# A change to a kernel

A Trainium2 kernel in raw Bass. Each change is traced through the code before it is run; then its result is given, and at the end why.

## The inputs

From the reference program:

~~~python
kernel_name = 'mk_recurrent_d2_jaxref_r8_7d2e1e'
~~~

The reference program's inputs, by name, type and shape:

~~~text
L0_attn_Z: float32 [8, 512, 128]
L0_attn_in_proj_w: float32 [512, 128]
L0_attn_conv_w: float32 [256, 4]
L0_attn_conv_b: float32 [256]
L0_attn_x_proj_w: float32 [40, 256]
L0_attn_dt_proj_w: float32 [256, 8]
L0_attn_dt_proj_b: float32 [256]
L0_attn_A_log: float32 [256, 16]
L0_attn_D: float32 [256]
L0_attn_out_proj_w: float32 [128, 256]
L0_attn_mlp_w1: float32 [512, 128]
L0_attn_mlp_b1: float32 [512]
L0_attn_mlp_w2: float32 [128, 512]
L0_attn_mlp_b2: float32 [128]
L0_attn_norm1_w: float32 [128]
L0_ffn_Wg: float32 [128, 24]
L0_ffn_W1: float32 [24, 128, 512]
L0_ffn_b1: float32 [24, 512]
L0_ffn_W2: float32 [24, 512, 128]
L0_ffn_b2: float32 [24, 128]
L0_ffn_ln_hid_w: float32 [4, 512]
L0_ffn_ln_hid_b: float32 [4, 512]
L0_ffn_ln_out_w: float32 [128]
L0_ffn_ln_out_b: float32 [128]
L1_attn_gamma: float32 [128]
L1_attn_w_qkv: float32 [3072, 128]
L1_attn_w_out: float32 [128, 1024]
L1_ffn_wg: float32 [128, 128]
L1_ffn_we: float32 [128, 128, 128]
~~~

## The kernel

This version passes the check below. Parts that the changes do not touch are left out, as marked.

~~~python
from contextlib import ExitStack
import numpy as np
import concourse.bass as bass
from concourse import mybir
F32 = mybir.dt.float32
BF16 = mybir.dt.bfloat16
U32 = mybir.dt.uint32
ALU = mybir.AluOpType
ACT = mybir.ActivationFunctionType
AX_X = mybir.AxisListType.X
P = 128
B, L, D = 8, 512, 128
N_TOK = B * L
NT = N_TOK // P
TB = L // P
DI, DS, DTR, KC = 256, 16, 8, 4
HALF = DI // P
# ... lines 18 to 20 left out
HG, E0, C0, HID = 4, 24, 86, 512
CP = 96
ROWS0 = HG * CP
CK = ROWS0 // P
# ... lines 25 to 29 left out
        self.eng, self.sem, self.n = eng, sem, 0
# ... lines 31 to 35 left out
class Scope:
    def __init__(self, nc, ctx, tag):
        self.nc, self.ctx, self.tag = nc, ctx, tag
    def sb(self, name, shape, dt=F32):
        return self.ctx.enter_context(self.nc.sbuf_tensor(f"{self.tag}_{name}", shape, dt))
    def ps(self, name, shape, dt=F32):
        return self.ctx.enter_context(self.nc.psum_tensor(f"{self.tag}_{name}", shape, dt))
    def sem(self, name):
        return self.ctx.enter_context(self.nc.semaphore(f"{self.tag}_{name}"))
# ... lines 45 to 47 left out
    def sb(self, name, shape, dt=F32):
        per_row = int(np.prod(shape[1:]))
        words = -(-per_row * mybir.dt.size(dt) // 4)
        part = self.buf[0:shape[0], self.used:self.used + words]
        self.used += words
        assert self.used <= self.buf.shape[1], name
        if dt is not F32:
            part = part.bitcast(dt)[:, 0:per_row]
        dims = "abcd"[:len(shape) - 1]
        return part.rearrange(f"p ({' '.join(dims)}) -> p {' '.join(dims)}", **dict(zip(dims, shape[1:])))
def bcast(ap, n):
    return ap.unsqueeze(2).broadcast_to([ap.shape[0], ap.shape[1], n])
def front_stage(nc, w, src_dram, xn_dram, x_rows, xn_rows, xnT, xT, z, pt, routing, early, late):
    with ExitStack() as ctx:
# ... lines 62 to 88 left out
        def on_vector(n):
            b, e = divmod(n, 4)
            return e < HALF and 2 * b + e > TB * 2
# ... lines 92 to 96 left out
        def _(sp):
# ... lines 98 to 114 left out
        def _(dve):
# ... lines 116 to 140 left out
            for _ in routing.vector(dve):
                pass
            for n in vector_products:
                b, e = divmod(n, 4)
                k = order.index(n)
# ... lines 146 to 157 left out
        def tensor_steps(pe):
            pe.wait_ge(folded, KC)
            for k, n in enumerate(order):
                b, e = divmod(n, 4)
                to = pj[:, k % 3, :]
                if k >= 3:
                    last_use = order[k - 3]
                    if on_vector(last_use):
                        pe.wait_ge(convolved, vector_products.index(last_use) + 1)
                    else:
                        pe.wait_ge(activated, scalar_products.index(last_use) + 1)
                if on_vector(n):
                    last = nc.tensor.matmul(to, w["in_T"][:, e * P:(e + 1) * P],
                                            xnT[:, b, KC - 1:KC - 1 + L], start=True, stop=True)
                elif e < HALF:
                    for tap in range(KC):
                        last = nc.tensor.matmul(to, taps[:, tap, e * P:(e + 1) * P],
                                                xnT[:, b, tap:tap + L], start=(tap == 0), stop=(tap == KC - 1))
                else:
                    for q in range(2):
                        at = KC - 1 + (2 * (e - HALF) + q) * P
                        last = nc.tensor.matmul(to[:, q * DI:(q + 1) * DI], xnT[:, b, at:at + P],
                                                w["in_T"][:, DI:2 * DI], start=True, stop=True)
                last.then_inc(product, 1)
                yield
        def scalar_steps(act):
            def silu_convolved(n):
                b, e = divmod(n, 4)
                y = xT[:, e, b * L:(b + 1) * L]
                act.wait_ge(convolved, vector_products.index(n) + 1)
                nc.scalar.activation(y, y, ACT.Silu, bias=w["conv_b"][:, e:e + 1]).then_inc(activated_late, 1)
            waiting = []
            for k, n in enumerate(order):
                b, e = divmod(n, 4)
                if on_vector(n):
                    waiting.append(n)
                else:
                    act.wait_ge(product, k + 1)
                    if e < HALF:
                        nc.scalar.activation(xT[:, e, b * L:(b + 1) * L], pj[:, k % 3, :], ACT.Silu,
                                             bias=w["conv_b"][:, e:e + 1]).then_inc(activated, 1)
                    else:
                        t = b * TB + 2 * (e - HALF)
# ... lines 201 to 208 left out
        def _(pe):
            pe.wait_ge(ident_in, 16)
            for g in range(B + 1):
                if g < B:
# ... lines 213 to 215 left out
                    for j in range(TB):
                        last = nc.tensor.transpose(pt[:, g % 2, j * P:(j + 1) * P], xn_rows[:, g * TB + j, :],
                                                   w["ident"])
                    last.then_inc(turned, 1)
# ... lines 220 to 224 left out
            side_by_side(tensor_steps(pe), routing.tensor(pe))
        @block.scalar
        def _(act):
            for g in range(B + 2):
# ... lines 229 to 237 left out
                if g >= 2:
                    act.wait_ge(turned, g - 1)
                    nc.scalar.activation(xnT[:, g - 2, KC - 1:PAD], pt[:, (g - 2) % 2, :],
                                         ACT.Copy).then_inc(evacuated, 1)
            act.wait_ge(early_in, 16 * (len(early) - 1))
            side_by_side(scalar_steps(act), routing.scalar(act))
def side_by_side(main, beside):
    for _ in main:
        next(beside, None)
    for _ in beside:
        pass
UNIT_SLOTS = 4
WIDE_FROM, WIDE_TO = 26, 42
# ... lines 251 to 256 stand in the diff
    RS = 4
    with ExitStack() as ctx:
        s = Scope(nc, ctx, "sc")
        negA = spare.sb("negA", [P, 2, DS])
        bc3 = s.sb("bc3", [96, 2, L], BF16)
        diagD = spare.sb("diagD", [P, HALF, P])
        dtr = s.sb("dtr", [DTR, L])
        dt = s.sb("dt", [P, 2, 2, L])
        u = s.sb("u", [P, 2, 2, L])
        lost = spare.sb("lost", [P, L])
        logs = s.sb("logs", [P, 2, L])
        rest = logs[0:96, 0, :]
# ... lines 269 to 274 stand in the diff
        chain = s.sem("chain")
        a_chain = s.sem("a_chain")
        exp_A = s.sem("exp_A")
        neg_A = s.sem("neg_A")
# ... lines 279 to 286 left out
        dt_product = s.sem("dt_product")
        mag_read = s.sem("mag_read")
        ln_ready = s.sem("ln_ready")
        dt_done = s.sem("dt_done")
# ... lines 291 to 296 stand in the diff
        diag_D = s.sem("diag_D")
        gated = s.sem("gated")
        y_turned = s.sem("y_turned")
# ... lines 300 to 313 stand in the diff
                act.wait_ge(xp_ready, b + 1)
                if b:
                    act.wait_ge(dt_product, 2 * b)
                nc.scalar.activation(dtr[:, :], p_x[96:96 + DTR, :], ACT.Copy).then_inc(dr_copied, 1)
# ... lines 318 to 324 stand in the diff
                nc.scalar.activation(mid, rest, ACT.Copy)
                nc.scalar.activation(bc3[32:64, b % 2, :], rest[32:64, :], ACT.Copy).then_inc(mid_copied, 1)
            def softplus_logs(b, h):
                n = 2 * b + h
# ... lines 329 to 331 left out
                    act.wait_ge(u_ready, n)
                nc.scalar.activation(dt[:, b % 2, h, :], p_x[:, :], ACT.Relu, bias=w["dt_b"][:, h:h + 1])
                nc.scalar.activation(lost[:, :], p_x[:, :], ACT.Abs, bias=w["dt_b"][:, h:h + 1]).then_inc(mag_read, 1)
                act.wait_ge(mag_read, n + 1)
# ... lines 336 to 341 stand in the diff
            nc.scalar.preload_act_table_set("natural_log_exp_and_others")
            nc.scalar.activation(negA[:, :, :], w["A_log"][:, :, :], ACT.Exp).then_inc(exp_A, 1)
            copy_dt_rank(0)
            copy_hi(0)
# ... lines 346 to 350 left out
            def decays(i, h):
                b, q = divmod(i, PAIRS)
# ... lines 353 to 355 left out
                if m >= 4:
                    act.wait_ge(scanned, m - 3)
# ... lines 358 to 364 left out
            for i in range(STEPS):
                b, q = divmod(i, PAIRS)
                if i + 1 < STEPS:
                    decays(i + 1, 0)
                if b + 1 < B and q == 0:
                    copy_hi(b + 1)
                if b + 1 < B and q == 1:
                    copy_mid(b + 1)
                yield
# ... lines 374 to 379 stand in the diff
                        softplus_logs(b + 1, 0)
                    if q == 4:
                        softplus_logs(b + 1, 1)
                if b and q in (5, 6):
                    take_yT(b - 1, q - 5)
                if b + 2 < B and q == 7:
                    copy_dt_rank(b + 2)
            for h in range(HALF):
                take_yT(B - 1, h)
        def tensor_steps(pe):
            def x_project(b):
# ... lines 391 to 394 left out
                for h in range(HALF):
# ... lines 396 to 398 left out
            def dt_project(b, h):
                n = 2 * b + h
                pe.wait_ge(dr_copied, b + 1)
                if h == 0:
                    pe.wait_ge(bc_read, b + 1)
                else:
# ... lines 405 to 423 stand in the diff
                else:
                    pe.wait_ge(diag_D, 1)
                for t in range(TB):
                    for h in range(HALF):
                        nc.tensor.matmul(p_y[:, t, h * P:(h + 1) * P], xT[:, h, b * L + t * P:b * L + (t + 1) * P],
                                         diagD[:, h, :], start=(t % 2 == 0 and h == 0), stop=False)
            def sum_states(i, j):
                b, q = divmod(i, PAIRS)
# ... lines 432 to 438 stand in the diff
                                               w["ident"], is_transpose=True, start=False,
                                               stop=(q == PAIRS - 1 and h == 1 and j == 1 and t % 2 == 1))
                ins.then_inc(hc_used, 1)
# ... lines 442 to 455 left out
            dt_project(0, 1)
            x_project(1)
            broadcast_b(0, 0)
# ... lines 459 to 466 stand in the diff
                    if q == 3:
                        dt_project(b + 1, 1)
                if b and q in (5, 6):
# ... lines 470 to 473 left out
                if i + 1 < STEPS:
                    broadcast_b(i + 1, 0)
                if i:
# ... lines 477 to 487 stand in the diff
            for h in range(HALF):
                turn_y(B - 1, h)
        def vector_steps(dve):
# ... lines 491 to 494 left out
            for h in range(HALF):
                ins = nc.vector.tensor_scalar(diagD[:, h, :], w["ident"], w["D"][:, h:h + 1], None, ALU.mult)
            ins.then_inc(diag_D, 1)
            def split_rest(b):
                dve.wait_ge(hi_copied, b + 1)
                nc.vector.tensor_tensor(rest, p_x[0:96, :], bc3[:, b % 2, :], ALU.subtract).then_inc(bc_read, 1)
            def split_low(b):
                dve.wait_ge(mid_copied, b + 1)
                nc.vector.tensor_tensor(bc3[64:96, b % 2, :], rest[64:96, :], mid[64:96, :],
# ... lines 504 to 516 left out
                                        ALU.mult).then_inc(u_ready, 1)
            def gate(b):
                dve.wait_ge(hc_used, 2 * PAIRS * (b + 1))
                t = slice(b * TB, (b + 1) * TB)
# ... lines 521 to 543 stand in the diff
            for h in range(HALF):
                softplus(0, h)
            for i in range(STEPS):
                b, q = divmod(i, PAIRS)
                times_b(i, 0)
                if i:
                    times_c(i - 1, 0)
# ... lines 551 to 561 stand in the diff
                    nc.vector.tensor_tensor_scan(st[:, m % RS, :, :].rearrange("p a b -> p (a b)"),
                                                 dA[:, m % 4, :, :].rearrange("p a b -> p (a b)"),
                                                 st[:, m % RS, :, :].rearrange("p a b -> p (a b)"),
                                                 0.0, ALU.mult, ALU.add).then_inc(scanned, 1)
# ... lines 566 to 572 left out
                yield from [None] * (slots(i) - 2)
            times_c(STEPS - 1, 0)
            times_c(STEPS - 1, 1)
            gate(B - 1)
        @block.scalar
        def _(act):
            side_by_side(scalar_steps(act), beside.scalar(act))
# ... lines 580 to 589 stand in the diff
        @block.sync
        def _(sp):
            beside.sync(sp)
def mamba_output_stage(nc, w, yT, xn_rows, s_rows, beside):
    with ExitStack() as ctx:
# ... lines 595 to 620 left out
        beside.s_ready = s_ready
# ... lines 622 to 626 left out
        def _(pe):
            def project(b):
                if b >= 2:
                    pe.wait_ge(o_used, b - 1)
                for j in range(TB):
                    for h in range(HALF):
# ... lines 633 to 681 left out
        def _(act):
# ... lines 683 to 690 left out
            def copy_turned(b):
# ... lines 692 to 694 left out
                nc.scalar.activation(zT[:, b % 2, :], p_t[:, :], ACT.Copy).then_inc(zT_ready, 1)
# ... lines 696 to 713 left out
            for b in range(B):
# ... lines 715 to 722 left out
                if b == MIDDLE + 1:
                    nc.scalar.activation(p_t[:, 0:D], w["norm1"], ACT.Copy).then_inc(norm_copied, 1)
# ... lines 725 to 736 left out
        def _(dve):
# ... lines 738 to 769 left out
            for b in range(B):
                t = tiles(b)
                link(nc.vector.tensor_tensor(s_rows[:, t, :], z[:, t, :],
                                             w["b2"][:, :].unsqueeze(1).broadcast_to([P, TB, D]), ALU.add))
# ... lines 774 to 794 left out
        def _(pool):
            beside.pool(pool)
        @block.sync
        def _(sp):
            beside.sync(sp)
class Routing:
    pass
GT_BATCHES = 3
def gate_rows(GT, t, n=1):
    stripe, at = divmod(t, GT_BATCHES * TB)
    return GT[32 * stripe:32 * stripe + E0, at * P:(at + n) * P]
# ... lines 806 to 808 left out
class Routing0:
    CHUNK = 16
    GAPS = (8, 6, 6, 5)
    def __init__(self, nc, ctx, w, r, xnT, p_n, spare):
# ... lines 813 to 826 left out
        self.A = [spare.sb(f"A{k}", [P, NT, CP], BF16) for k in range(2)]
# ... lines 828 to 833 left out
        self.tabf = s.sb("tabf", [P, CK, E0])
# ... lines 835 to 856 left out
    def tensor(self, pe):
        nc, w, m, acc, p_n, p_t = self.nc, self.w, self.m, self.acc, self.p_n, self.p_t
        TC, NCH, steps = self.CHUNK, self.NCH, self.steps
        yield from [None] * self.GAPS[0]
        pe.wait_ge(self.masks, 1)
        for k in range(2):
            for c in range(NCH):
# ... lines 864 to 873 left out
                if k:
                    total = acc[0][:, steps:steps + 1, :].broadcast_to([P, steps_c, HG * E0])
                    ins = nc.tensor.matmul(out, w["ones"], total, start=False, stop=True)
                ins.then_inc(self.counted, 1)
        yield from [None] * self.GAPS[1]
        pe.wait_ge(self.onehots, 1)
        for h in range(HG):
            for i in range(steps):
                t = i * HG + h
                for k in range(2):
                    for first, end, piece, row in PLACES[h]:
                        ins = nc.tensor.matmul(p_t[row:row + end - first, piece * 2 * E0:(piece + 1) * 2 * E0],
# ... lines 886 to 889 left out
        yield from [None] * self.GAPS[2]
# ... lines 891 to 898 left out
    def scalar(self, act):
        nc = self.nc
        yield from [None] * self.GAPS[3]
# ... lines 902 to 904 left out
        yield from [None] * (sum(self.GAPS[0:3]) - self.GAPS[3])
        for b in range(B):
            act.wait_ge(self.g_turned, b + 1)
            nc.scalar.activation(gate_rows(self.r.GT, b * TB, TB), self.p_l[0:E0, b % 2, :], ACT.Copy).then_inc(
                self.g_copied, 1)
            yield
    def vector(self, dve):
# ... lines 912 to 932 left out
        for k in range(2):
            v.tensor_tensor(m[k][:, :, :], w["iota"][:, 0:E0].unsqueeze(1).broadcast_to([P, NT, E0]),
# ... lines 935 to 956 left out
        for k in range(2):
            link(v.tensor_tensor(A[k][:, :, :], w["iota"][:, 0:CP].unsqueeze(1).broadcast_to([P, NT, CP]),
# ... lines 959 to 965 left out
        for k in range(2):
            ins = v.tensor_tensor(rows[:, k, :].rearrange("p (a b) -> p a b", b=HG),
                                  rows[:, k, :].rearrange("p (a b) -> p a b", b=HG),
                                  w["group_base"][:, 0:HG].unsqueeze(1).broadcast_to([P, steps, HG]), ALU.add)
# ... lines 970 to 978 left out
        pt = self.p_t[:, 0:CK * 2 * E0].rearrange("p (h a c) -> p h a c", h=CK, a=2)
# ... lines 980 to 986 left out
class Moe0Experts:
    TILES = 2
    UNITS = NT // TILES
    AHEAD = 2
    WORDS = 10752
    def __init__(self, nc, ctx, w, r, arena, xn_dram, W1, y1_dram, r_dram, W2, y2_dram, gathered):
# ... lines 993 to 1001 left out
        first, middle, second = (Arena(arena[:, 3 * HID:]) for _ in range(3))
        self.xg = first.sb("xg", [P, 4, CK, D])
        self.xgT = first.sb("xgT", [P, 2, ROWS0])
        self.out1 = first.sb("out1", [P, 2, CK, HID])
# ... lines 1006 to 1008 left out
        self.rg = second.sb("rg", [P, 3, CK, HID])
        self.rT = second.sb("rT", [P, 3, FC * P])
        self.out2 = second.sb("out2", [P, 2, CK, D])
# ... lines 1012 to 1021 left out
        self.scanned = self.u_ready = None
# ... lines 1023 to 1044 left out
    def sync(self, sp):
        for e in range(E0 + 1):
            if e < E0:
                if e >= 3:
                    sp.wait_ge(self.piece_made, (CK + 1) * (e - 2))
                sp.dma_start(self.w1[:, e % 3, :], self.W1[e]).then_inc(self.w1_in[e % 3], 16)
            if e:
                f = e - 1
                sp.wait_ge(self.piece_read, (CK + 1) * (f + 1))
                sp.dma_start(self.y1_dram[f].rearrange("(k p) n -> p k n", p=P),
                             self.out1[:, f % 2, :, :]).then_inc(self.stored1[f % 2], 16)
        sp.wait_ge(self.piece_made, (CK + 1) * E0)
# ... lines 1057 to 1061 left out
        for u in range(self.UNITS):
# ... lines 1063 to 1066 left out
        for e in range(E0):
            if 1 <= e and e + 2 < E0:
                sp.wait_ge(self.product2, CK * e)
# ... lines 1070 to 1075 left out
    def pool(self, pool):
        nc, r = self.nc, self.r
        def gather_x(e):
            if e >= E0:
                return
            if e >= 4:
                pool.wait_ge(self.piece_made, (CK + 1) * (e - 4) + 1)
            for h in range(CK):
# ... lines 1084 to 1096 left out
        def wait_window(i):
            b, q = divmod(i - 1, DS // 2)
            if q in (3, 6):
                pool.wait_ge(self.u_ready, 2 * (b + 1) + (q - 3) // 3 + 1)
            else:
# ... lines 1102 to 1108 stand in the diff
            nc.gpsimd.tensor_tensor(ro, ro, self.w["ln_w"][:, g, :], ALU.mult).then_inc(self.p_chain, 1)
            pool.wait_ge(self.p_chain, u + 1)
            nc.gpsimd.tensor_tensor(ro, ro, self.w["ln_b"][:, g, :], ALU.add).then_inc(self.weighted, 1)
        def gather_r(e):
            if e >= E0:
                return
            if e >= 3:
                pool.wait_ge(self.turned2, CK * (e - 2))
            for h in range(CK):
                nc.gpsimd.indirect_dma_start(
                    out=self.rg[:, e % 3, h, :], out_offset=None, in_=self.r_rows,
                    in_offset=bass.IndirectOffsetOnAxis(ap=r.tab[:, h, e:e + 1], axis=0),
                ).then_inc(self.gathered2[e % 3], 16)
        for e in range(self.AHEAD):
# ... lines 1123 to 1146 stand in the diff
            k = (CK + 1) * e
            if e:
                pe.wait_ge(self.piece_read, k - 1)
            pe.wait_ge(self.gathered1[e % 4], 16 * CK * (e // 4 + 1))
            for g in range(CK):
# ... lines 1152 to 1154 left out
        for e in range(E0):
            for h in range(CK):
                k = (CK + 1) * e + 1 + h
                if h == 0:
                    pe.wait_ge(self.piece_read, (CK + 1) * e + 1)
# ... lines 1160 to 1164 left out
                if h == CK - 1 and e + 1 < E0:
                    turn(e + 1)
                yield
        yield from [None] * UNIT_SLOTS
        for u in range(self.UNITS + 4):
            for slot in range(UNIT_SLOTS):
                t = 2 * u + slot
                if slot < 2 and t < NT:
                    if t < 2:
                        pe.wait_ge(self.piece_read, (CK + 1) * E0 - 1 + t)
# ... lines 1175 to 1185 left out
        yield from [None] * UNIT_SLOTS
        def product(n):
            e, h = divmod(n, CK)
# ... lines 1189 to 1197 left out
        for n in range(E0 * CK):
            e, h = divmod(n, CK)
            if h == 0:
                pe.wait_ge(self.gathered2[e % 3], 16 * CK * (e // 3 + 1))
# ... lines 1202 to 1212 left out
        product(E0 * CK - 1)
    def scalar(self, act):
        nc, bank, ro = self.nc, self.bank, self.ro
        def copy_turned(e):
            k = (CK + 1) * e
            act.wait_ge(self.piece_made, k + 1)
            nc.scalar.activation(self.xgT[:, e % 2, :], bank[:, k % 2, 0:ROWS0], ACT.Copy).then_inc(
                self.piece_read, 1)
        copy_turned(0)
        for e in range(E0):
            if e >= 2:
                act.wait_ge(self.stored1[e % 2], 16 * (e // 2))
            for h in range(CK):
                k = (CK + 1) * e + 1 + h
                act.wait_ge(self.piece_made, k + 1)
                nc.scalar.activation(self.out1[:, e % 2, h, :], bank[:, k % 2, :], ACT.Copy).then_inc(
                    self.piece_read, 1)
                if h == CK - 1 and e + 1 < E0:
                    copy_turned(e + 1)
                yield
        def diagonals(t):
            if t < NT:
                if t >= 2:
                    act.wait_ge(self.biased, t - 1)
                for k in range(2):
                    ins = nc.scalar.activation(self.diag[:, t % 2, k, :], self.w["ident"], ACT.Copy,
                                               scale=self.r.wk[:, k, t:t + 1])
                ins.then_inc(self.diag_ready, 1)
        def refine(n):
# ... lines 1242 to 1248 left out
            nc.scalar.activation(less, self.mv[:, t, 0], ACT.Copy, scale=-1.0)
# ... lines 1250 to 1257 left out
            for k in tiles:
                ins = nc.scalar.activation(self.stats[:, k, 0:1], self.stats[:, k, 0:1], ACT.Copy,
# ... lines 1260 to 1266 left out
            for k in tiles:
                ins = nc.scalar.activation(self.rstd[:, k:k + 1], self.rstd[:, k:k + 1], ACT.Copy,
# ... lines 1269 to 1272 left out
            for k in tiles:
                ins = nc.scalar.activation(self.nm[:, k:k + 1], self.stats[:, k, 2:3], ACT.Copy,
# ... lines 1275 to 1279 left out
        yield from [None] * UNIT_SLOTS
        for u in range(self.UNITS + 4):
# ... lines 1282 to 1286 left out
            if 2 <= u < self.UNITS + 2:
# ... lines 1288 to 1298 left out
            root = iter(refine(n)) if 0 <= n < self.UNITS else iter(())
            next(root, None)
            if u < self.UNITS:
                for t in range(2 * u, 2 * u + 2):
# ... lines 1303 to 1306 left out
                    nc.scalar.activation(self.hb[:, t % 4, :], bank[:, t % 2, :], ACT.Copy).then_inc(
# ... lines 1308 to 1311 left out
            for _ in root:
                pass
            yield
            yield
        yield from [None] * UNIT_SLOTS
        def copy_out(e):
            act.wait_ge(self.product2, CK * (e + 1))
            if e >= 2:
                act.wait_ge(self.stored2[e % 2], 16 * (e // 2))
            nc.scalar.activation(self.out2[:, e % 2, :, :].rearrange("p a b -> p (a b)"), bank[:, 1, 0:CK * D],
                                 ACT.Copy).then_inc(self.out2_ready, 1)
        for e in range(E0):
            for h in range(CK):
                n = CK * e + h
# ... lines 1326 to 1328 left out
                nc.scalar.activation(self.rT[:, n % 3, :], bank[:, 0, :], ACT.Copy).then_inc(self.rT_ready, 1)
# ... lines 1330 to 1333 left out
    def vector(self, dve):
# ... lines 1335 to 1338 left out
        yield from [None] * (CK * E0 + UNIT_SLOTS)
        for u in range(self.UNITS + 4):
            if 1 <= u <= self.UNITS:
# ... lines 1342 to 1345 left out
            yield from [None] * UNIT_SLOTS
class Moe0Output:
# ... lines 1348 to 1350 left out
    def __init__(self, nc, ctx, w, r, y2_dram, xn_dram, xn_rows, s_rows, x_dram, x_rows, weights,
# ... lines 1352 to 1354 left out
        self.before = [16 * CK * E0 // 4] * 4 + [32 * NT // 4] * 4 + [16 * CK * E0 // 3] * 3 + [0] * 5
# ... lines 1356 to 1402 left out
    def pool(self, pool):
        nc, r, w = self.nc, self.r, self.w
        def gather(t):
            if t >= self.YK:
                pool.wait_ge(self.combined, t - self.YK + 1)
            for k in range(2):
                nc.gpsimd.indirect_dma_start(
                    out=self.yk[:, t % self.YK, k, :], out_offset=None, in_=self.y2_rows,
                    in_offset=bass.IndirectOffsetOnAxis(ap=r.back[:, k, t:t + 1], axis=0),
                ).then_inc(self.gathered[t % self.YK], 16)
        for t in range(NT):
            gather(t)
        pool.wait_ge(self.weights_in, 16 * len(self.weights))
        for q in range(2 * self.CHUNKS - 2):
            self.weigh_on_pool(pool, q)
    def weigh_on_pool(self, pool, q):
# ... lines 1419 to 1421 left out
        nc.gpsimd.tensor_tensor(o, o, w["ln_out_w"][:, :].unsqueeze(1).broadcast_to([P, 4, D]),
                                ALU.mult).then_inc(self.p_chain, 1)
        pool.wait_ge(self.p_chain, q + 1)
        nc.gpsimd.tensor_tensor(o, o, w["ln_out_b"][:, :].unsqueeze(1).broadcast_to([P, 4, D]),
# ... lines 1426 to 1443 left out
    def weigh_on_vector(self, dve, q):
# ... lines 1445 to 1447 left out
        self.link(dve, v.tensor_tensor(o, o, w["ln_out_w"][:, :].unsqueeze(1).broadcast_to([P, 4, D]), ALU.mult))
        v.tensor_tensor(o, o, w["ln_out_b"][:, :].unsqueeze(1).broadcast_to([P, 4, D]),
# ... lines 1450 to 1506 left out
def attention_input_stage(nc, w, xn_dram, x_rows, xn_rows, xaT, M, N, loads):
    with ExitStack() as ctx:
# ... lines 1509 to 1546 left out
        def _(sp):
# ... lines 1548 to 1562 left out
        def _(dve):
# ... lines 1564 to 1592 left out
        def _(pool):
# ... lines 1594 to 1610 left out
        def _(pe):
# ... lines 1612 to 1656 left out
        def _(act):
            for g in range(B + 3):
# ... lines 1659 to 1667 left out
                if 2 <= g <= B + 1:
# ... lines 1669 to 1672 left out
                    nc.scalar.activation(xnT[:, b % 2, :], p_n[:, b % 2, :], ACT.Copy).then_inc(evacuated, 1)
                if 3 <= g <= B + 2:
# ... lines 1675 to 1678 left out
                    nc.scalar.activation(xaT[:, b, :], p_a[:, b % 2, :], ACT.Copy, scale=w["gamma"]).then_inc(
                        xaT_ready, 1)
                if 3 <= g <= 6:
# ... lines 1682 to 1684 left out
                    nc.scalar.activation(dst, p_w[:, n % 2, :], ACT.Copy,
                                         scale=-SCALE if n < 2 else 1.0).then_inc(fold_copied, 1)
def attention_stage(nc, w, xaT, M, N, s_rows, beside):
    NI = B * NH
    BANKS = [(3,), (2, 0), (1,)]
    with ExitStack() as ctx:
        s = Scope(nc, ctx, "at")
# ... lines 1692 to 1713 left out
        beside.s_rows_added = out_used
# ... lines 1715 to 1721 left out
        def tensor_steps(pe):
# ... lines 1723 to 1742 left out
            def score(n):
                b, h = divmod(n, NH)
                pe.wait_ge(q_copied, n + 1)
                for k, tiles in enumerate(BANKS):
                    if n:
                        pe.wait_ge(maxed, 3 * (n - 1) + k + 1)
                    for i in tiles:
                        bank, c = SIM_AT[i]
                        K = (i + 1) * P
# ... lines 1752 to 1754 left out
            def turn(n):
# ... lines 1756 to 1758 left out
                for part, keys in enumerate(((0,), (1, 3), (2,))):
# ... lines 1760 to 1773 left out
            def weigh(n):
                b, h = divmod(n, NH)
                pe.wait_ge(v_copied, NH * (b + 1))
                if n:
                    pe.wait_ge(out_used, n)
                pe.wait_ge(pT_ready, 3 * (n + 1))
                for i in range(TB):
                    for j in range(i + 1):
                        bank, c = PT_AT[j]
                        ins = nc.tensor.matmul(p_o[:, i, :], pT[:, n % 2, bank, c + (i - j) * P:c + (i - j + 1) * P],
                                               V[:, b % 2, j, h * D:(h + 1) * D], start=(j == 0), stop=(j == i))
                ins.then_inc(out_ready, 1)
# ... lines 1786 to 1793 left out
            for n in range(NI):
# ... lines 1795 to 1801 left out
                weigh(n)
        def scalar_steps(act):
            def copy_query(n):
# ... lines 1805 to 1807 left out
                nc.scalar.activation(qT[:, n % 3, :], query_bank(n), ACT.Copy).then_inc(q_copied, 1)
            def copy_value(k):
# ... lines 1810 to 1814 left out
                nc.scalar.activation(V[:, b % 2, t, half * 512:(half + 1) * 512], value_bank(k),
                                     ACT.Copy).then_inc(v_copied, 1)
            def exps(n):
                if n >= 4:
                    act.wait_ge(out_used, n - 3)
                for k, tiles in enumerate(BANKS):
                    act.wait_ge(maxed, 3 * n + k + 1)
                    for i in tiles:
                        bank, c = SIM_AT[i]
                        K = (i + 1) * P
                        row = pr[:, n % 3, bank, c:c + K]
                        ins = nc.scalar.activation(row, row, ACT.Exp, scale=-1.0, bias=nmx[:, n % 2, i:i + 1],
# ... lines 1827 to 1845 left out
        def vector_steps(dve):
            link = Chain(dve, chain)
            v = nc.vector
            def maxima(n):
                for k, tiles in enumerate(BANKS):
                    dve.wait_ge(scores, 3 * n + k + 1)
                    for i in tiles:
                        bank, c = SIM_AT[i]
                        K = (i + 1) * P
# ... lines 1855 to 1889 left out
        def _(pe):
            side_by_side(tensor_steps(pe), beside.tensor(pe))
        @block.scalar
        def _(act):
            side_by_side(scalar_steps(act), beside.scalar(act))
        @block.vector
        def _(dve):
            side_by_side(vector_steps(dve), beside.vector(dve))
        @block.gpsimd
        def _(pool):
            side_by_side((None for _ in range(NI)), beside.pool(pool))
        @block.sync
        def _(sp):
            beside.sync(sp)
class Moe1:
    EG = 4
# ... lines 1906 to 2051 left out
    def tensor(self, pe):
        nc, w, bank = self.nc, self.w, self.bank
        yield from [None] * self.COUNT_SLOT
        for k in range(2):
            for c in range(self.NC):
# ... lines 2057 to 2066 left out
                if k:
                    total = self.acc[0][:, NT - 1:NT, :].broadcast_to([P, TB, E1])
# ... lines 2069 to 2071 left out
        yield from [None] * (self.TABLE_SLOT - self.COUNT_SLOT - 2 * self.NC)
# ... lines 2073 to 2084 left out
        yield from [None] * (self.EXPERT_SLOT - self.TABLE_SLOT - self.NC)
# ... lines 2086 to 2094 left out
        for q in range(self.NP):
# ... lines 2096 to 2098 left out
            for j in range(2 * self.EG):
                i, row = divmod(j, self.EG)
                ins = nc.tensor.matmul(bank[row * C1:(row + 1) * C1, (2 + i) * D:(3 + i) * D],
# ... lines 2102 to 2108 left out
    def scalar(self, act):
        nc = self.nc
        yield from [None] * self.EXP_STEP
# ... lines 2112 to 2120 left out
        yield from [None] * (self.EXPERT_SLOT - self.EXP_STEP - NT // 2)
        def copy_turned(q):
# ... lines 2123 to 2125 left out
            nc.scalar.activation(self.xgT[:, q % 2, :], self.bank[:, 0:2 * P], ACT.Copy).then_inc(self.xT_ready, 1)
        copy_turned(0)
        for q in range(self.NP):
# ... lines 2129 to 2131 left out
            nc.scalar.activation(self.out[:, q % 4, :, :].rearrange("p i d -> p (i d)"), self.bank[:, 2 * D:4 * D],
                                 ACT.Copy).then_inc(self.copied, 1)
# ... lines 2134 to 2137 left out
        yield from [None] * (self.SILU_STEP - self.EXPERT_SLOT - 2 * self.NP)
# ... lines 2139 to 2142 left out
    def vector(self, dve):
# ... lines 2144 to 2164 left out
        def place(n):
# ... lines 2166 to 2172 left out
        def one_hots(out, values, width, n):
            return v.tensor_tensor(out, self.w["iota"][:, 0:width].unsqueeze(1).broadcast_to([P, n, width]),
# ... lines 2175 to 2221 left out
        for step in range(self.FINAL_STEP):
# ... lines 2223 to 2226 left out
            if self.COUNT_STEP <= step < self.COUNT_STEP + 2 * self.NC:
                place(step - self.COUNT_STEP)
# ... lines 2229 to 2251 left out
def clear_semaphores(nc):
    released = sorted(int(n) for n in nc.released_uncleared_semaphores)
    with nc.Block() as block:
        @block.gpsimd
        def _(pool):
# ... lines 2257 to 2261 left out
def program(nc, a, out):
    with ExitStack() as top:
# ... lines 2264 to 2275 left out
        def resident(scope, names):
            pairs = []
            for n in names:
# ... lines 2279 to 2281 left out
                whole = buf[tuple(slice(None) for _ in shape)]
                w[n] = whole
                flat = whole
                if shape[0] == 1:
# ... lines 2286 to 2288 left out
                    src = src.broadcast_to([P, src.shape[1]])
                pairs.append((flat, src))
# ... lines 2291 to 2295 left out
        with ExitStack() as moe:
            F = Scope(nc, moe, "moe")
            r = Routing()
            r.tab = F.sb("tab", [P, CK, E0], U32)
# ... lines 2300 to 2304 left out
            mw = resident(H, ["xproj_T", "dt_T", "dt_b", "A_log", "D", "sel"])
# ... lines 2306 to 2341 left out
def laid_out(i):
# ... lines 2343 to 2349 left out
    xp = i["L0_attn_x_proj_w"].T.reshape(HALF, P, DTR + 2 * DS).transpose(1, 0, 2)
    sel = np.zeros((96, 2 * DS, P), bf16)
    for row in range(96):
        sel[row, row % (2 * DS)] = 1
    qkv = i["L1_attn_w_qkv"].reshape(3 * NH, D, D).transpose(1, 0, 2)
    return {
# ... lines 2356 to 2358 left out
        "conv_cols": c(i["L0_attn_conv_w"].reshape(HALF, P, KC).transpose(1, 0, 2)),
        "conv_b": c(i["L0_attn_conv_b"].reshape(HALF, P).T),
        "xproj_T": c(np.concatenate([xp[:, :, DTR:]] * 3 + [xp[:, :, :DTR]], axis=2)),
        "dt_T": c(i["L0_attn_dt_proj_w"].T),
        "dt_b": c(i["L0_attn_dt_proj_b"].reshape(HALF, P).T),
        "A_log": c(i["L0_attn_A_log"].reshape(HALF, P, DS).transpose(1, 0, 2)),
        "D": c(i["L0_attn_D"].reshape(HALF, P).T),
        "out_T": c(i["L0_attn_out_proj_w"].T.reshape(HALF, P, D).transpose(1, 0, 2)),
# ... lines 2367 to 2393 left out
        "sel": c(sel.reshape(96, 2 * DS * P)),
    }
def kernel(**inputs):
    import concourse.bacc as bacc
    from concourse.bass_utils import run_bass_kernel_spmd
# ... lines 2399 to 2406 left out
~~~

## The check

Each version is built for the chip and then run in the instruction-level simulator with its race detector on. The run must end, and the outputs must be finite and agree with the reference within bounds. A version can fail by a data race, a semaphore race, a deadlock, NaN or inf, wrong values, a read of memory that it has not written, or a refusal by the build. The simulator fills memory that was never written with NaN and refuses most reads of bytes that still belong to an earlier tile.

## Change 1, to the kernel above

~~~diff
--- before.py
+++ after.py
@@ -251,6 +251,11 @@
 def slots(i):
     return 4 if i % 2 or WIDE_FROM <= i < WIDE_TO else 3
 STEP_OF = [i for i in range(B * DS // 2) for _ in range(slots(i))]
+def weigh_step(u):
+    return STEP_OF[CK * E0 + UNIT_SLOTS + UNIT_SLOTS * (u + 4)]
+WEIGH_STEPS = {weigh_step(u) for u in range(NT // 2)}
+def pooled(i):
+    return i + 1 < B * DS // 2 and i + 1 not in WEIGH_STEPS and i % 3 != 2
 def scan_stage(nc, w, xT, z, spare, beside):
     PAIRS = DS // 2
     STEPS = B * PAIRS
@@ -269,6 +274,7 @@
         mid = logs[0:96, 1, :].bitcast(BF16)[:, 0:L]
         dA = s.sb("dA", [P, 4, 2, L])
         st = s.sb("st", [P, RS, 2, L])
+        c_row = spare.sb("c_row", [P, L])
         p_bc = s.ps("p_bc", [P, 3, L])
         p_y = s.ps("p_y", [P, TB, DI])
         p_x = s.ps("p_x", [P, L])
@@ -291,6 +297,8 @@
         u_ready = s.sem("u_ready")
         row_ready = s.sem("row_ready")
         row_used = s.sem("row_used")
+        c_copied = s.sem("c_copied")
+        c_weighed = s.sem("c_weighed")
         hc_used = s.sem("hc_used")
         decay_ready = s.sem("decay_ready")
         scanned = s.sem("scanned")
@@ -300,14 +308,26 @@
         yT_ready = s.sem("yT_ready")
         beside.scanned, beside.u_ready = scanned, u_ready
         block = ctx.enter_context(nc.Block())
-        def b_row(i, j):
-            return 4 * i + 2 * j
-        def c_row(i, j):
-            return 4 * i + 2 * j + 5
-        rows_in_order = sorted([b_row(i, j) for i in range(STEPS) for j in range(2)] +
-                               [c_row(i, j) for i in range(STEPS) for j in range(2)])
-        def rows_to(k):
-            return sum(1 for n in rows_in_order if n <= k)
+        rows_in_order = []
+        for i in range(STEPS + 1):
+            if i < STEPS:
+                rows_in_order.append(("b", i, 0))
+            if i:
+                rows_in_order.append(("c", i - 1, 0))
+            if i < STEPS:
+                rows_in_order.append(("b", i, 1))
+            if i and not pooled(i - 1):
+                rows_in_order.append(("c", i - 1, 1))
+            if i < STEPS and pooled(i):
+                rows_in_order.append(("c", i, 1))
+        place = {row: n for n, row in enumerate(rows_in_order)}
+        pool_steps = [i for i in range(STEPS) if pooled(i)]
+        def copied_row(row):
+            return row[0] == "c" and row[2] == 1 and pooled(row[1])
+        def used_on_vector(row):
+            return sum(1 for r in rows_in_order[:place[row] + 1] if not copied_row(r))
+        def row_bank(row):
+            return p_bc[:, place[row] % 3, :]
         def scalar_steps(act):
             link = Chain(act, a_chain)
             def copy_dt_rank(b):
@@ -318,7 +338,8 @@
             def copy_hi(b):
                 act.wait_ge(xp_ready, b + 1)
                 if b >= 2:
-                    act.wait_ge(row_ready, rows_to(c_row(PAIRS * (b - 1) - 1, 1)))
+                    i = PAIRS * (b - 1) - 1
+                    act.wait_ge(row_ready, max(place["c", i, 0], place["c", i, 1]) + 1)
                 nc.scalar.activation(bc3[:, b % 2, :], p_x[0:96, :], ACT.Copy).then_inc(hi_copied, 1)
             def copy_mid(b):
                 act.wait_ge(bc_read, b + 1)
@@ -336,6 +357,13 @@
                 link(nc.scalar.activation(logs[:, 0, :], lost[:, :], ACT.Exp, scale=-1.0))
                 nc.scalar.activation(lost[:, :], logs[:, 0, :], ACT.Identity, bias=1.0).then_inc(sum_ready, 1)
                 nc.scalar.activation(logs[:, 1, :], logs[:, 0, :], ACT.Ln, bias=1.0).then_inc(ln_ready, 1)
+            def copy_c(i):
+                n = pool_steps.index(i)
+                row = ("c", i, 1)
+                act.wait_ge(row_ready, place[row] + 1)
+                if n:
+                    act.wait_ge(c_weighed, n)
+                nc.scalar.activation(c_row[:, :], row_bank(row), ACT.Copy).then_inc(c_copied, 1)
             def take_yT(b, h):
                 act.wait_ge(y_turned, 2 * b + h + 1)
                 nc.scalar.activation(xT[:, h, b * L:(b + 1) * L], p_x[:, :], ACT.Copy).then_inc(yT_ready, 1)
@@ -374,6 +402,8 @@
                 yield
                 if i + 1 < STEPS:
                     decays(i + 1, 1)
+                if pooled(i):
+                    copy_c(i)
                 yield from [None] * (slots(i) - 2)
                 if b + 1 < B:
                     if q == 2:
@@ -405,19 +435,24 @@
                     pe.wait_ge(mag_read, n)
                 nc.tensor.matmul(p_x[:, :], w["dt_T"][:, h * P:(h + 1) * P], dtr[:, :],
                                  start=True, stop=True).then_inc(dt_product, 1)
-            def broadcast(k, b, n):
-                if rows_to(k - 3):
-                    pe.wait_ge(row_used, rows_to(k - 3))
-                nc.tensor.matmul(p_bc[:, k % 3, :], w["sel"][:, n * P:(n + 1) * P], bc3[:, b % 2, :], start=True,
+            def broadcast(row, b, n):
+                at = place[row]
+                if at >= 3:
+                    last = rows_in_order[at - 3]
+                    if copied_row(last):
+                        pe.wait_ge(c_copied, pool_steps.index(last[1]) + 1)
+                    else:
+                        pe.wait_ge(row_used, used_on_vector(last))
+                nc.tensor.matmul(row_bank(row), w["sel"][:, n * P:(n + 1) * P], bc3[:, b % 2, :], start=True,
                                  stop=True).then_inc(row_ready, 1)
             def broadcast_b(i, j):
                 b, q = divmod(i, PAIRS)
                 if q == 0 and j == 0:
                     pe.wait_ge(bc_done, b + 1)
-                broadcast(b_row(i, j), b, 2 * q + j)
+                broadcast(("b", i, j), b, 2 * q + j)
             def broadcast_c(i, j):
                 b, q = divmod(i, PAIRS)
-                broadcast(c_row(i, j), b, DS + 2 * q + j)
+                broadcast(("c", i, j), b, DS + 2 * q + j)
             def start_y(b):
                 if b:
                     pe.wait_ge(gated, b)
@@ -432,7 +467,10 @@
                 m = 2 * i % RS
                 if q == 0 and j == 0:
                     start_y(b)
-                pe.wait_ge(row_used, rows_to(c_row(i, j)))
+                if copied_row(("c", i, j)):
+                    pe.wait_ge(c_weighed, pool_steps.index(i) + 1)
+                else:
+                    pe.wait_ge(row_used, used_on_vector(("c", i, j)))
                 for h in range(HALF):
                     for t in range(TB):
                         ins = nc.tensor.matmul(p_y[:, t, h * P:(h + 1) * P], st[:, m + h, j, t * P:(t + 1) * P],
@@ -459,8 +497,10 @@
             broadcast_b(0, 1)
             for i in range(STEPS):
                 b, q = divmod(i, PAIRS)
-                if i:
+                if i and not pooled(i - 1):
                     broadcast_c(i - 1, 1)
+                if pooled(i):
+                    broadcast_c(i, 1)
                 if b + 1 < B:
                     if q == 1:
                         dt_project(b + 1, 0)
@@ -477,11 +517,13 @@
                     sum_states(i - 1, 0)
                 broadcast_c(i, 0)
                 yield
-                if i:
+                if i and not pooled(i - 1):
                     sum_states(i - 1, 1)
                 if i + 1 < STEPS:
                     broadcast_b(i + 1, 1)
                 yield from [None] * (slots(i) - 2)
+                if i and pooled(i - 1):
+                    sum_states(i - 1, 1)
             broadcast_c(STEPS - 1, 1)
             sum_states(STEPS - 1, 0)
             sum_states(STEPS - 1, 1)
@@ -521,23 +563,23 @@
                 nc.vector.tensor_tensor(z[:, t, :], p_y[:, :, :], z[:, t, :], ALU.mult).then_inc(gated, 1)
             def times_b(i, j):
                 b, q = divmod(i, PAIRS)
-                k = b_row(i, j)
-                dve.wait_ge(row_ready, rows_to(k))
+                row = ("b", i, j)
+                dve.wait_ge(row_ready, place[row] + 1)
                 if q == 0 and j == 0:
                     dve.wait_ge(u_ready, 2 * b + 2)
                 m = 2 * i
                 if m >= RS and j == 0:
                     dve.wait_ge(hc_used, m - RS + 2)
                 nc.vector.tensor_tensor(st[:, m % RS:m % RS + 2, j, :], u[:, b % 2, :, :],
-                                        p_bc[:, k % 3, :].unsqueeze(1).broadcast_to([P, HALF, L]),
+                                        row_bank(row).unsqueeze(1).broadcast_to([P, HALF, L]),
                                         ALU.mult).then_inc(row_used, 1)
             def times_c(i, j):
                 m = 2 * i % RS
-                k = c_row(i, j)
-                dve.wait_ge(row_ready, rows_to(k))
+                row = ("c", i, j)
+                dve.wait_ge(row_ready, place[row] + 1)
                 dve.wait_ge(scanned, 2 * i + 2)
                 states = st[:, m:m + 2, j, :]
-                nc.vector.tensor_tensor(states, states, p_bc[:, k % 3, :].unsqueeze(1).broadcast_to([P, HALF, L]),
+                nc.vector.tensor_tensor(states, states, row_bank(row).unsqueeze(1).broadcast_to([P, HALF, L]),
                                         ALU.mult).then_inc(row_used, 1)
             split_rest(0)
             split_low(0)
@@ -551,11 +593,11 @@
                 if q == 1 and b:
                     gate(b - 1)
                 times_b(i, 1)
-                if i:
+                if i and not pooled(i - 1):
                     times_c(i - 1, 1)
                 yield
                 yield
-                dve.wait_ge(row_used, rows_to(b_row(i, 1)))
+                dve.wait_ge(row_used, used_on_vector(("b", i, 1)))
                 for h in range(HALF):
                     m = 2 * i + h
                     dve.wait_ge(decay_ready, m + 1)
@@ -580,10 +622,20 @@
         @block.tensor
         def _(pe):
             side_by_side(tensor_steps(pe), beside.tensor(pe))
+        def pool_steps_of(pool):
+            for i in range(STEPS):
+                if i and pooled(i - 1):
+                    n = pool_steps.index(i - 1)
+                    m = 2 * (i - 1) % RS
+                    pool.wait_ge(c_copied, n + 1)
+                    pool.wait_ge(scanned, 2 * i)
+                    states = st[:, m:m + 2, 1, :]
+                    nc.gpsimd.tensor_tensor(states, states, c_row[:, :].unsqueeze(1).broadcast_to([P, HALF, L]),
+                                            ALU.mult).then_inc(c_weighed, 1)
+                yield from [None] * slots(i)
         @block.gpsimd
         def _(pool):
-            for _ in beside.pool(pool):
-                pass
+            side_by_side(pool_steps_of(pool), beside.pool(pool))
         @block.vector
         def _(dve):
             side_by_side(vector_steps(dve), beside.vector(dve))
@@ -1102,7 +1154,7 @@
                 pool.wait_ge(self.scanned, 2 * i)
         def weigh(u):
             pool.wait_ge(self.centred, 2 * u + 2)
-            wait_window(STEP_OF[(CK * E0 + UNIT_SLOTS) + UNIT_SLOTS * (u + 4)])
+            wait_window(weigh_step(u))
             t = 2 * u
             ro = self.ro[:, t % 6:t % 6 + 2, :]
             g = slice(t % HG, t % HG + 2)
@@ -1123,24 +1175,24 @@
             gather_x(e)
         for e in range(E0):
             gather_x(e + self.AHEAD)
-            yield
+            yield from [None] * CK
         for i in range(2):
             pool.wait_ge(self.stored1[i], 16 * (E0 // 2))
         gather_y(0)
-        yield
+        yield from [None] * UNIT_SLOTS
         for u in range(self.UNITS + 4):
             gather_y(u + 1)
-            if 3 <= u < self.UNITS + 3:
-                weigh(u - 3)
-            yield
+            if 4 <= u:
+                weigh(u - 4)
+            yield from [None] * UNIT_SLOTS
         for i in range(3):
             pool.wait_ge(self.stored_r[i], 16 * len(range(i, self.UNITS, 3)))
         for e in range(self.AHEAD):
             gather_r(e)
-        yield
+        yield from [None] * UNIT_SLOTS
         for e in range(E0):
             gather_r(e + self.AHEAD)
-            yield
+            yield from [None] * CK
     def tensor(self, pe):
         nc, w, bank = self.nc, self.w, self.bank
         def turn(e):
~~~

### Trace

**1. Inventory of the hunks.**
- Module level: `weigh_step`, `WEIGH_STEPS`, `pooled(i)`.
- `c_row` [P, L], fp32, in `spare`; semaphores `c_copied`, `c_weighed`.
- Row numbering becomes the list `rows_in_order`, with `place`, `used_on_vector` and `row_bank` (p_bc, 3 banks).
- `copy_hi` waits on `row_ready` at a new value; ScalarE gains `copy_c`.
- TensorE: `broadcast` waits by row kind, `broadcast_c(i, 1)` moves earlier for pooled steps, and `sum_states(i-1, 1)` moves to the end of the iteration and waits on `c_weighed`.
- VectorE: `times_c(i-1, 1)` is skipped when pooled, with new wait values.
- GpSimd: the multiply of `st[:, m:m+2, 1, :]` by `c_row`, paired with `beside.pool`.
- Moe0Experts.pool: yields match the slots, and `weigh(u-4)` replaces `weigh(u-3)`.

**2. Which steps are pooled?** Slots: steps 0..25 give 13·3+13·4 = 91, steps 26..41 give 64 (to 155), and steps 42..63 give 77, so 232 in all. `weigh_step(u)` is `STEP_OF[92+4u]`. u=0 gives step 26, and u=15 gives index 152, step 41. WEIGH_STEPS is therefore 26..41. Pooled steps are 0,1,3,4,…,22,24, then 42,43,45,…,60,61. Steps 25..40, 41, 62 and 63 are not pooled. No index leaves STEP_OF.

**3. Does TensorE issue rows in list order?** The list starts b00, b01, c01, then b10, c00, b11, c11, then b20, c10, b21. Step 2 is not pooled, so next come b30, c20, b31, c21, c31.
TensorE issues b00 and b01 before the loop. Iteration 0 issues c01, b10, c00, b11; iteration 1 issues c11, b20, c10, b21; iteration 2 issues b30, c20, b31; iteration 3 issues c21 (`not pooled(i - 1)`), then c31. These agree.
At the end, iteration 63 issues c(62,1) and c(63,0), then c(63,1) follows the loop, as listed. `place + 1` is a correct `row_ready` value everywhere.

**4. Does the vector count agree?** VectorE runs b(i,0), c(i-1,0), b(i,1), and c(i-1,1) only if not pooled. That is the list without copied rows, so the in-order `row_used` equals `used_on_vector`. The wait before the scan covers VectorE's own write of b(i,1), as before.

**5. Bank reuse in p_bc.** Three banks of 2 KiB rotate by place. Place n waits for the consumer of n-3: `c_copied` at `pool_steps.index + 1` for a copied row, else `row_used`. For c11 at place 6, the last user is b10 at place 3. For b20 at place 7 it is c00. For b21 at place 9 it is c11, copied, so `c_copied >= 2`. ScalarE's read thus precedes the rewrite, and other engines are on other banks. No PSUM conflict arises.

**6. c_row ownership.** `copy_c` writes it after `c_weighed >= n`, where n counts the earlier pooled steps. GpSimd reads it after `c_copied >= n+1`. Write and read alternate strictly. The first read follows the first write, so there is no NaN.

**7. st ownership.** GpSimd in step i waits `scanned >= 2i`, which covers both scans of step i-1, and touches only j=1. `times_c(i-1, 0)` touches j=0, so the two are disjoint. `sum_states(i-1, 1)` waits `c_weighed`. The slot is rewritten by `times_b(i+1, ·)`, whose j=0 call waits `hc_used >= 2(i+1)-2 = 2i`, so sums 0..i-1 are finished. Ordering runs GpSimd, TensorE, VectorE. Sum order (0 then 1, step by step) is unchanged, so `start_y`, the stop flags and `gate`'s `hc_used` value keep their meaning.

**8. Does copy_hi free bc3 safely?** With c(i,1) now possibly before c(i,0), the maximum of the two places is awaited; every other row of that block precedes it. For b=2, i is 7, which is pooled: c(7,1) is issued in iteration 7 before c(7,0), also in iteration 7. Both come before ScalarE's iteration 8 needs them.

**9. Cycle in the main loop?**
- TensorE iteration i needs b(i,0), c(i-1,0) and b(i,1) used by VectorE iteration i, and `copy_c(i)` from ScalarE iteration i.
- VectorE iteration i needs sums to i-2, which TensorE completes at the end of iteration i-1.
- `copy_c(i)` needs c(i,1), issued at the top of TensorE iteration i before `dt_project`, and the GpSimd multiply of step i-1 at most.
- That multiply needs `scanned` 2i and `copy_c(i-1)`, both from iteration i-1.
- For q=1, `gate(b-1)` needs step 8b-1's sums, completed in TensorE iteration 8b.

Every edge points backward, so no cycle appears.

**10. Could the paired work on GpSimd hold a multiply for ever?** `gather_x(e+2)` stands at slot 3e and waits for a turn that TensorE makes at slot 3e-7. TensorE needs expert e+1 at slot 3e+2, and it was issued at slot 3e-3. The `stored1` wait stands at slot 72 (step 20); its last copy is ScalarE's slot 71, and step 19's multiply was issued before slot 70.
`gather_r(e+2)` stands at 160+3e and waits `turned2 >= 3e`, which TensorE reaches at slot 159+3e. Within a step, that needs nothing later from GpSimd. The end is 160+72 = 232, exactly the slot total.

**11. weigh moved by one unit.** u runs 4..19, so units 0..15 are all weighed. Unit u stands at slot 92+4u, matching `weigh_step(u)`, so its `scanned` or `u_ready` wait is for the previous step. No multiply is pooled between steps 25 and 40, so a late `centred` cannot starve `sum_states` there; after u=15 in step 41, the next multiply is in step 43. Does `gather_y(u+1)` preceding `weigh(u-4)` close a cycle? The lines with the buffer waits are left out. The printed ScalarE loop handles unit u-2 from u=2 on; if the `ro` write sits there, it needs the weigh three units back, issued one iteration earlier on GpSimd.

**12. Legality and space.** The GpSimd multiply has only SBUF fp32 operands, and PSUM is reached by ScalarE's copy; the Trainium skill says GpSimd cannot touch PSUM. The copied row needs no partition move, so the consecutive-instruction hazard between the Q7 cores does not apply to it. `spare` grows from 800 to 1312 words among the printed allocations. Its length and what aliases it are left out. The same parameter name carries two A tables of 1536 words each in Routing0, though that may be another arena.

**13. Weighing.** No printed line yields a fault. The riskiest new access is GpSimd's in-place write of `st[..., 1, :]`, closed by `scanned` before it and `pe.wait_ge(c_weighed, ...)` after it. The residual risk is the unseen extent of `spare` and the unseen waits in the experts' units. The forecast is a pass.

Verdict before the run: it passes the check (chance of passing: 83 in 100).

### Result

The version passed the check. It also gave the right result on a Trainium2 chip.

## Why change 1 passed

A near version deadlocked:

~~~text
DeadlockException: Deadlock detected!
simulate(): machine quiescent with 24 timeline(s) still parked — deadlock:
  core 0 I-1049: parked on SemWait { wait: SyncWait { sync_type: semaphore, id: 155, ant_name: Some("e_piece_made"), wait_mode: sem_ge_imm, wait_value: Some(4), wait_reg: None }, receive_overhead_ns: 8 }
  core 0 I-2889: parked on SemWait { wait: SyncWait { sync_type: semaphore, id: 201, ant_name: Some("sc_c_copied"), wait_mode: sem_ge_imm, wait_value: Some(1), wait_reg: None }, receive_overhead_ns: 29 }
[cut]
~~~

From that version to this one:

~~~diff
--- before.py
+++ after.py
@@ -403,7 +403,7 @@
                 if i + 1 < STEPS:
                     decays(i + 1, 1)
-                yield from [None] * (slots(i) - 2)
                 if pooled(i):
                     copy_c(i)
+                yield from [None] * (slots(i) - 2)
                 if b + 1 < B:
                     if q == 2:
~~~

The easiest place to break was ScalarE's queue, which carries both `copy_c(i)` and the expert copies. The line that keeps it right is `copy_c(i)` standing before `yield from [None] * (slots(i) - 2)`.

In step 0, TensorE issues c(0,1), at place 2. `broadcast_b(1, 1)` is place 5, the same bank, so it waits `c_copied` >= 1. TensorE's third expert slot comes after that wait. It makes the fourth piece: the turn is 1, and h = 0, 1, 2 make 2, 3, 4.

In the near version ScalarE ran its own third slot before `copy_c(0)`. That slot waits `piece_made` >= (CK+1)·0+1+2+1 = 4. TensorE waited for the copy, and the copy sat behind a wait for TensorE's next piece. The message shows both values: `e_piece_made` at 4, and `sc_c_copied` at 1. The first is ScalarE's. The second is likely TensorE's, though GpSimd's first multiply waits for the same value and the printed part names no engine.

With the copy first, ScalarE needs only pieces 1 to 3, made before `broadcast_b(1, 1)`, and c(0,1), issued at the top of the step. The rule, that an in-order queue holds everything behind a parked wait, comes from the code and the message.

The trace in hindsight. The forecast was right, but the trace passed over the risk that mattered. Step 9 decided it and has the one false statement: "Every edge points backward". `broadcast_b(i+1, 1)` in TensorE's step i waits for `copy_c(i)` of the same step (place 5 on place 2 for i = 0), so position within the step decides. Step 9 left out the expert work paired on ScalarE and TensorE; step 10 tested pairing only on GpSimd.

The other recounted numbers hold: 232 slots, weigh steps 26 to 41, places 6, 7 and 9, 1312 words. Step 11's doubt about `gather_y` and step 12's about the length of `spare` rested on left-out lines; the passing build and run settle both for this version.

To carry over. When a copy that frees a PSUM bank moves to an engine whose queue also carries interleaved work, check slot by slot that no wait ahead of the copy needs work that the waiting producer issues only after its wait for that bank.
